# A change to a kernel

A Trainium2 kernel in Tile. Each change is traced through the code before it is run; then its result is given, and at the end why.

## The inputs

From the reference program:

~~~python
kernel_name = 'mk_adj_resnorm_d2_adj_512_bfedf4'
def setup_inputs(seed: int = 0):
    np.random.seed(seed)
    _w = jnp.asarray
    def _rec_inputs():
        import jax
        import jax.numpy as jnp
        _gk = jax.random.key(seed)
        x = -0.0003929 + 0.9999 * jax.random.normal(jax.random.fold_in(_gk, 1), (64, 256, 512), jnp.float32)
        _a = jax.random.bernoulli(jax.random.fold_in(_gk, 2), 0.125, (64, 256, 256))
        _a = jnp.logical_or(_a, jnp.swapaxes(_a, -1, -2))
        _a = jnp.logical_or(_a, jnp.eye(256, dtype=bool))
        _af = _a.astype(jnp.float32)
        _af = _af * jax.random.uniform(jax.random.fold_in(_gk, 3), (64, 256, 256), jnp.float32, 0.05, 1)
        adj = _af
        _nm = jnp.ones((64, 256), dtype=bool)
        nodemask = jnp.where(_nm, 1.0, 0.0).astype(jnp.float32)
        return x, adj, nodemask
    x, adj, nodemask = _rec_inputs()
    def _L0_gnn_setup():
        import jax, jax.numpy as jnp
        import numpy as np
        EPS = 1e-06
        key = jax.random.key(seed)
        k1, k2, k3 = jax.random.split(key, 3)
        B, N, F, O = (8, 4096, 512, 512)
        x = jax.random.normal(k1, (B, N, F), dtype=jnp.float32)
        adj = jax.random.uniform(k2, (B, N, N), dtype=jnp.float32)
        W = jax.random.normal(k3, (O, 2 * F), dtype=jnp.float32) * (1.0 / np.sqrt(2 * F))
        return {'x': x, 'adj': adj, 'W': W}
    _L0_gnn_all = _L0_gnn_setup()
    _L0_gnn_in = {k: v for k, v in _L0_gnn_all.items() if k in ('W', )}
    del _L0_gnn_all
    def _L1_gnn_setup():
        import jax, jax.numpy as jnp
        import numpy as np
        B, N, IN_DIM, ATT_DIM = (2, 8192, 512, 512)
        key = jax.random.key(seed)
        k1, k2, k3, k4 = jax.random.split(key, 4)
        X = jax.random.normal(k1, (B, N, IN_DIM), dtype=jnp.float32)
        adj = jax.random.uniform(k2, (B, N, N), dtype=jnp.float32)
        mask = jnp.ones((B, N), dtype=jnp.float32)
        Wqk = jax.random.normal(k3, (IN_DIM, 2 * ATT_DIM), dtype=jnp.float32) / np.sqrt(IN_DIM)
        Wv = jax.random.normal(k4, (IN_DIM, IN_DIM), dtype=jnp.float32) / np.sqrt(IN_DIM)
        return {'X': X, 'adj': adj, 'mask': mask, 'Wqk': Wqk, 'Wv': Wv}
    _L1_gnn_all = _L1_gnn_setup()
    _L1_gnn_in = {k: v for k, v in _L1_gnn_all.items() if k in ('Wqk', 'Wv', )}
    del _L1_gnn_all
    return {
        "x": x,
        "adj": adj,
        "nodemask": nodemask,
        "L0_gnn_W": _L0_gnn_in["W"],
        "L1_gnn_Wqk": _L1_gnn_in["Wqk"],
        "L1_gnn_Wv": _L1_gnn_in["Wv"],
    }
~~~

## The kernel

This version passes the check below. Lines that stand in the diff are not repeated here, as marked.

~~~python
# ... lines 1 to 5 stand in the diff
from concourse._compat import with_exitstack
from concourse.masks import make_identity
F32 = mybir.dt.float32
BF16 = mybir.dt.bfloat16
AF = mybir.ActivationFunctionType
OP = mybir.AluOpType
AX = mybir.AxisListType
P = 128
Q = 32
DEG_EPS = 1e-6
LN_EPS = 1e-5
A11, A21, A12, A22 = ((u, v) for u in range(2) for v in range(2))
S1, S2, S3, S4 = range(4)
class Side:
    def __init__(self, pool, name):
        self.pool, self.name = pool, name
        self.a = pool.tile([P, 2, 2, 2, 2, P], F32, name=name)
        self.s = self.i = None
    def open_sums(self):
        self.s = self.pool.tile([P, 2, 4, 2, P], F32, name=self.name + "_s")
        self.i = self.pool.tile([P, 4, 3, P], F32, name=self.name + "_i")
    def block(self, s, ks):
        return self.s[:, ks, s] if isinstance(s, int) else self.a[:, ks, s[0], :, s[1]]
    def chunk(self, s, k, e):
# ... lines 30 to 35 stand in the diff
    tc: tile.TileContext,
    x: bass.AP,
    x_t: bass.AP,
    adj: bass.AP,
    adj_t: bass.AP,
    mask_t: bass.AP,
    w_t: bass.AP,
    wqk_t: bass.AP,
    wv: bass.AP,
    out: bass.AP,
):
    nc = tc.nc
    B, N, F = x.shape
    A = wqk_t.shape[0] // 2
    NT, NF, NA = N // P, F // P, A // P
    H, HF = NF // 2, F // 2
    NP = B // 2
    assert NT == 2 and NF == 4 and B % 2 == 0
    inv_scale = 1.0 / float(A) ** 0.5
    nc.scalar.preload_act_table_set("natural_log_exp_and_others")
    const = ctx.enter_context(tc.tile_pool(name="const", bufs=1))
    pool = ctx.enter_context(tc.tile_pool(name="pool", bufs=1))
    small = ctx.enter_context(tc.tile_pool(name="small", bufs=4))
    psum = ctx.enter_context(tc.tile_pool(name="psum", bufs=1, space=bass.MemoryType.PSUM))
    dram = ctx.enter_context(tc.tile_pool(name="dram", bufs=2, space=bass.MemoryType.DRAM))
# ... lines 61 to 87 stand in the diff
    def load_adj(j):
        adjs[j] = pool.tile([P, 2, NT, N], F32, name="adj", bufs=2)
        for k in range(2):
            first(adjs[j][:, k], adj_t[2 * j + k].rearrange("(t p) i -> p t i", p=P))
    def load_rows(j):
        rows[j] = pool.tile([P, 2 * NT * F], F32, name="turn")[:, :2 * NT * N].rearrange(
            "p (k t n) -> p k t n", k=2, t=NT)
        for k in range(2):
            first(rows[j][:, k], adj[2 * j + k].rearrange("(t p) j -> p t j", p=P))
    def load_x(j):
        xs[j] = pool.tile([P, 2, NT, F], F32, name="x")
        for k in range(2):
            first(xs[j][:, k], x[2 * j + k].rearrange("(t p) f -> p t f", p=P))
    def load_xT(j):
        Xs[j] = Side(pool, "xT")
        for k in range(2):
            first(Xs[j].a[:, k].rearrange("p h e t n -> p (h e) (t n)"),
                   x_t[2 * j + k].rearrange("(c p) n -> p c n", p=P))
    w0 = const.tile([P, 2 * NF, F], F32, name="w0")
    w1 = const.tile([P, 2 * NF, F], F32, name="w1")
    setup = ExitStack()
    sp = setup.enter_context(tc.tile_pool(name="setup", bufs=1))
    wqk = sp.tile([P, 2 * NA, F], F32, name="wqk")
    for a in range(NA):
        src = wqk_t.rearrange("(h a p) f -> a p h f", p=P, h=2)[a]
        first(wqk.rearrange("p (h a) f -> a p h f", h=2)[a], src)
    w0_of = w_t.rearrange("(k h p) o -> k p h o", p=P, h=H)
    for k in (0, 2):
        first(w0[:, k * H:(k + 1) * H, :], w0_of[k])
    load_xT(0)
    for k in (3, 1):
        first(w0[:, k * H:(k + 1) * H, :], w0_of[k])
    load_adj(0)
    load_rows(0)
    load_x(0)
    mask_sb = const.tile([P, B, NT], F32, name="mask_sb")
    first(mask_sb, mask_t)
    first(w1[:, NF:, :], wv.rearrange("(c p) o -> p c o", p=P))
# ... lines 126 to 137 stand in the diff
               ones[:, None, :].to_broadcast([1, F // P, P]), start=True)
    for pair in banks:
        fill(pair)
    def weight_product(c, ps):
        def unit(a):
# ... lines 143 to 169 stand in the diff
        return sides
    def outer_sums(X, eng, ks=slice(0, 2)):
# ... lines 172 to 210 stand in the diff
        s = lambda r: X.i[:, r, n]
        lo, hi = w[:, :HF], w[:, HF:]
        fifth = []
# ... lines 214 to 263 stand in the diff
        def twice(ps, s, b, start=True):
            for k in range(2):
                mm(ps[:, k * HF:(k + 1) * HF], a[s][:, k], w[b][:, k], start=start and k == 0)
        def of(ps):
# ... lines 268 to 357 stand in the diff
        row = rows_w[j] = small.tile([P, P // Q, 2 * NT * Q], F32, name="row", bufs=1)
        d = rows_d.pop(j).rearrange("(a c) q -> a c q", c=Q)[:, :2 * NT, :]
# ... lines 360 to 437 stand in the diff
    def layer1(j, q, o, u, y):
# ... lines 439 to 479 stand in the diff
    pu, py, pf, pw = banks
    open1 = None
    late = None
    for j in range(NP):
# ... lines 484 to 490 stand in the diff
            load_adj(j)
            sumsA[j] = adj_sums(j)
        u, y, o = pf, py, pu
        ys[j] = pool.tile([P, 2, NT, F], F32, name="y")
        a1, a2, a3, a4, a5, a6, a7 = layer0(j, o, u, y)
        i = inner("P1", X, W0, pw[0], u, a1)
        k = inner("P5", X, W0, pw[1], y, a5)
        m = inner("P2", X, W0, pw[0], o, a2)
        p, q = pairs(u, X, S2, W0["T2"], a6), pairs(u, X, S3, W0["T3"], a7)
        r, s = pairs(y, X, S4, W0["B22"], a3), pairs(u, X, A22, W0["T4"], a4)
        if j == 0:
            f = weight_product(2, pu[0]) + weight_product(3, pu[1])
# ... lines 503 to 511 stand in the diff
            fetch_scores(j - 2)
# ... lines 513 to 543 stand in the diff
            k = inner("P2", Y, W1, y[0], o2, b2)
            run("s s j a b s j c d s j e k j g k f", s=s, j=jj, k=k, **g)
        if j + 1 < NP:
# ... lines 547 to 575 stand in the diff
    send_scores(j - 1)
    fetch_scores(j - 1)
    flush()
    sumsM[j] = adj_sums(j)
# ... lines 580 to 589 stand in the diff
    aggs[j] = late.tile([P, 2, NT, F], F32, name="agg")
    q = pool.tile([P, 2, NT, F], F32, name="y")[:, :, 0]
    b1, b2, b3, b4, b5, b6, b7, b8 = layer1(j, q, o, u, y)
    g = gather(sumsM.pop(j), T, aggs[j], pw[0], o[1], o[0])
    run("i a i b i c i d e f g", i=inner("P1", X, W1, pw[1], u, b1), **g)
    flush()
    vs[j] = [late.tile([P, NT, F], F32, name="v", bufs=2) for _ in range(2)]
    h, q = pairs(u, X, S2, W1["T2"], b6), pairs(u, X, S3, W1["T3"], b7)
    run("m h i h m h i h m q i q m q q i", m=inner("P2", X, W1, pw[1], o, b2), h=h, q=q,
        i=inner("P5", X, W1, pw[0], y, b5))
    b8()
    run("h h h h", h=pairs(u, X, A22, W1["T4"], b4))
    w = small.tile([P, 2, NT], F32, name="w", bufs=1)
    scale_scores(j, w)
    run("h h h h", h=pairs(y, X, S4, W1["B22"], b3))
    probs[j] = small.tile([P, 2, NT], F32, name="probs", bufs=2)
    for k in range(2):
        softmax_last(j, k, w, (pw, pu)[k])
    finish(j)
    flush()
def kernel(x, adj, nodemask, L0_gnn_W, L1_gnn_Wqk, L1_gnn_Wv):
    import numpy as np
    import concourse.bacc as bacc
    from concourse.bass_utils import run_bass_kernel_spmd
    B, N, F = x.shape
    nc = bacc.Bacc("TRN2", target_bir_lowering=False, num_devices=1, dynamic_dma_scratch_size=1024)
    given = {
        "x": np.ascontiguousarray(x),
        "x_t": np.ascontiguousarray(np.transpose(x, (0, 2, 1))),
        "adj": np.ascontiguousarray(adj),
        "adj_t": np.ascontiguousarray(np.transpose(adj, (0, 2, 1))),
        "mask_t": np.ascontiguousarray(np.transpose(np.reshape(nodemask, (B, N // P, P)), (2, 0, 1))),
        "w_t": np.ascontiguousarray(np.transpose(L0_gnn_W)),
        "wqk_t": np.ascontiguousarray(np.transpose(L1_gnn_Wqk)),
        "wv": np.ascontiguousarray(L1_gnn_Wv),
    }
    args = [nc.dram_tensor(n, a.shape, mybir.dt.from_np(a.dtype), kind="ExternalInput").ap()
            for n, a in given.items()]
    args.append(nc.dram_tensor("out", (B, N, F), F32, kind="ExternalOutput").ap())
    with tile.TileContext(nc) as tc:
        resnorm_kernel(tc, *args)
    r = run_bass_kernel_spmd(nc, [given], core_ids=[0])
    return r.results[0]["out"]
~~~

## The check

Each version is built for the chip and then run in the instruction-level simulator with its race detector on. The run must end, and the outputs must be finite and agree with the reference within bounds. A version can fail by a data race, a semaphore race, a deadlock, NaN or inf, wrong values, a read of memory that it has not written, or a refusal by the build. The simulator fills memory that was never written with NaN and refuses most reads of bytes that still belong to an earlier tile. Tile gives a tile its slot at its first write; tiles of one tag take their slots in the order in which the code first writes them, while other ready work may be reordered; a deadlock over slots is found when the kernel is built. The race detector takes semaphore waits and drains, with what follows from them, as order. Queue order serves between TensorE's matmuls and transposes, except in the row-tile case below; on another engine it does not order a compute instruction's write after an earlier compute instruction's read, whatever the distance. It also counts as data races, when nothing orders them, two engines on one PSUM bank and 32-partition quadrant, reads included; two matmuls from different row tiles of one tiling mode into one bank and quadrant; and two Pool instructions in which different Q7 cores both read or both write the same 16 partitions, the cores being counted from each operand's start partition. A wait on an engine's compute instruction covers its earlier compute instructions. Most reads of SBUF or PSUM bytes last written under another tensor's name are refused, padding included.

## Change 1, to the kernel above

~~~diff
--- before.py
+++ after.py
@@ -1,5 +1,5 @@
 from collections import deque
-from contextlib import ExitStack, nullcontext
+from contextlib import ExitStack
 import concourse.bass as bass
 import concourse.tile as tile
 from concourse import mybir
@@ -30,6 +30,17 @@
         return self.s[:, k, s, e] if isinstance(s, int) else self.a[:, k, s[0], e, s[1]]
     def first_row(self, k, e):
         return self.a[:, k, :, e, 0]
+class InOrder:
+    def __init__(self, tc, engine, clock, cost):
+        self.tc, self.engine, self.clock, self.cost, self.free = tc, engine, clock, cost, 0.0
+    def __getattr__(self, name):
+        def do(out, *args, **kwargs):
+            size = 1
+            for n in out.shape[1:]:
+                size *= n
+            self.free = max(self.free, self.clock[0]) + self.cost(name, size)
+            return self.tc.keep_in_program_order(getattr(self.engine, name)(out, *args, **kwargs))
+        return do
 @with_exitstack
 def resnorm_kernel(
     ctx: ExitStack,
@@ -61,27 +72,43 @@
     banks = [[psum.tile([P, F], F32, name=f"bank{2 * n + k}") for k in range(2)] for n in range(4)]
     (adjs, rows, xs, Xs, rdegs, sumsA, sumsM, owns, ys, zs, aggs, vs, x1Ts, scores, columns, rows_d, rows_w,
      probs) = ({} for _ in range(18))
-    late_work, spare = deque(), [0.0]
-    def tick(us):
-        spare[0] = min(spare[0] + us, 1.5)
-        while late_work and spare[0] > 0.0:
-            cost, work = late_work.popleft()
-            spare[0] -= cost
-            work()
-    def flush():
-        while late_work:
-            late_work.popleft()[1]()
-    def soon(us=0.7):
-        spare[0] -= us
+    clock, chains = [0.0], []
+    vec = InOrder(tc, nc.vector, clock, lambda name, n: 0.07 + n / 960)
+    act = InOrder(tc, nc.scalar, clock,
+                  lambda name, n: 0.07 + n / 1200 if name == "copy" else 0.2 + n / 1000)
+    gp = InOrder(tc, nc.gpsimd, clock, lambda name, n: 0.0)
+    room = {vec: 0.4, act: 0.3}
+    def queue(rank, name, *steps):
+        chains.append((rank, name, [clock[0]], deque(steps)))
+        chains.sort(key=lambda c: c[0])
+    def step(chain):
+        _, _, ready, steps = chain
+        eng, work = steps.popleft()
+        work()
+        ready[0] = eng.free + 0.3 if steps and steps[0][0] is not eng else 0.0
+        if not steps:
+            chains.remove(chain)
+    def tick():
+        while True:
+            for c in list(chains):
+                if c[2][0] <= clock[0] and c[3][0][0].free <= clock[0] + room[c[3][0][0]]:
+                    step(c)
+                    break
+            else:
+                return
+    def flush(*names):
+        while True:
+            c = next((c for c in chains if not names or c[1] in names), None)
+            if not c:
+                return
+            step(c)
     def run(order, **units):
         for name in order.split():
             units[name].pop(0)()
-    vector, places, tops = [None], [None], [None, None]
-    def behind(ins):
-        return tc.issue_after(ins) if ins else nullcontext()
+    places = [None]
     def mm(ps, a, b, start=False):
-        i = nc.tensor.matmul(ps, a, b, start=start, stop=True, skip_group_check=True)
-        tc.keep_in_program_order(i)
+        tc.keep_in_program_order(nc.tensor.matmul(ps, a, b, start=start, stop=True, skip_group_check=True))
+        clock[0] += 0.86 if ps.shape[-1] == F else 0.43
     def first(out, in_):
         return tc.keep_in_program_order(nc.sync.dma_start(out, in_))
     send = first
@@ -126,12 +153,12 @@
     ident = const.tile([P, P], F32, name="ident")
     make_identity(nc, ident)
     eps = const.tile([P, 1], F32, name="eps")
-    nc.vector.memset(eps, LN_EPS)
+    vec.memset(eps, LN_EPS)
     wide = [const.tile([P, Q], F32, name=f"wide{k}") for k in (0, 1)]
     for w in wide:
-        nc.vector.memset(w, 0.0)
+        vec.memset(w, 0.0)
     ones = const.tile([1, P], BF16, name="ones")
-    nc.vector.memset(ones, 1.0)
+    vec.memset(ones, 1.0)
     def fill(pair):
         for k in range(2):
             mm(pair[k].rearrange("p (a n) -> p a n", n=P), ones,
@@ -143,27 +170,28 @@
             def go():
                 mm(ps, wqk[:, a, c * P:(c + 1) * P], wqk[:, NA + a, :], start=(a == 0))
                 if a == NA - 1:
-                    nc.scalar.copy(w1[:, c, :], ps)
-                tick(0.85)
+                    act.copy(w1[:, c, :], ps)
+                tick()
             return go
         return [unit(a) for a in range(NA)]
-    def weight_sums(w, name):
+    def weight_sums(w, name, do):
         b11, b21, b12, b22 = (w[:, k * H:(k + 1) * H, :] for k in range(4))
         t1, t2, t4 = (const.tile([P, H, F], F32, name=f"{name}{k}") for k in (1, 2, 4))
         it = const.tile([P, 3, 3, HF], F32, name=f"{name}i")
         sides = {"B22": b22, "T2": t2, "T3": b12, "T4": t4}
-        nc.vector.tensor_sub(t1, b12, b11)
-        nc.vector.tensor_sub(t2, b22, t1)
-        nc.vector.tensor_sub(b12, b22, b12)
-        nc.vector.tensor_sub(t4, b21, t2)
+        sub = lambda *args: do(lambda: vec.tensor_sub(*args))
+        sub(t1, b12, b11)
+        sub(t2, b22, t1)
+        sub(b12, b22, b12)
+        sub(t4, b21, t2)
         both = w[:, :NF, :].rearrange("p (h e) f -> p h e f", h=2)
         for b, k in ((both, slice(0, 2)), (t1[:, None], slice(2, 3))):
             c11, c12, c21, c22 = (b[:, :, e, h * HF:(h + 1) * HF] for e in range(2) for h in range(2))
             i1, i2, i4 = (it[:, r, k] for r in range(3))
-            nc.vector.tensor_sub(i1, c12, c11)
-            nc.vector.tensor_sub(i2, c22, i1)
-            nc.vector.tensor_sub(c12, c22, c12)
-            nc.vector.tensor_sub(i4, c21, i2)
+            sub(i1, c12, c11)
+            sub(i2, c22, i1)
+            sub(c12, c22, c12)
+            sub(i4, c21, i2)
         for n, (p, b) in enumerate((("P1", b11), ("P2", b21), ("P5", t1))):
             sides[p] = {"B11": b[:, 0, :HF], "B21": b[:, 1, :HF], "B22": b[:, 1, HF:], "T3": b[:, 0, HF:],
                         "T1": it[:, 0, n], "T2": it[:, 1, n], "T4": it[:, 2, n]}
@@ -172,39 +200,46 @@
         if X.s is None:
             X.open_sums()
         a = lambda s: X.block(s, ks)
-        eng.tensor_add(a(S1), a(A21), a(A22))
-        eng.tensor_sub(a(S2), a(S1), a(A11))
-        eng.tensor_sub(a(S3), a(A11), a(A21))
-        eng.tensor_sub(a(S4), a(A12), a(S2))
-    def inner_sums(X, eng):
-        for ks, b in ((slice(0, 2), X.first_row), (slice(2, 3), lambda k, e: X.s[:, k, S1:S1 + 1, e])):
-            a11, a12, a21, a22 = (b(k, e) for k in range(2) for e in range(2))
-            i = [X.i[:, r, ks] for r in range(4)]
-            for to, op, c, d in ((i[0], OP.add, a21, a22), (i[1], OP.subtract, i[0], a11),
-                                 (i[2], OP.subtract, a11, a21), (i[3], OP.subtract, a12, i[1])):
-                tc.keep_in_program_order(eng.tensor_tensor(to, c, d, op=op))
+        return [(eng, lambda: eng.tensor_add(a(S1), a(A21), a(A22))),
+                (eng, lambda: eng.tensor_sub(a(S2), a(S1), a(A11))),
+                (eng, lambda: eng.tensor_sub(a(S3), a(A11), a(A21))),
+                (eng, lambda: eng.tensor_sub(a(S4), a(A12), a(S2)))]
+    def run_now(steps):
+        for _, work in steps:
+            work()
+    def inner_sums(X, eng, part):
+        if X.s is None:
+            X.open_sums()
+        ks, b = ((slice(0, 2), X.first_row), (slice(2, 3), lambda k, e: X.s[:, k, S1:S1 + 1, e]))[part]
+        a11, a12, a21, a22 = (b(k, e) for k in range(2) for e in range(2))
+        i = [X.i[:, r, ks] for r in range(4)]
+        for to, op, c, d in ((i[0], OP.add, a21, a22), (i[1], OP.subtract, i[0], a11),
+                             (i[2], OP.subtract, a11, a21), (i[3], OP.subtract, a12, i[1])):
+            eng.tensor_tensor(to, c, d, op=op)
     def adj_sums(j):
         a, s = adjs[j], pool.tile([P, 4, 2, P], F32, name="sa", bufs=2)
         a11, a21, a12, a22 = (a[:, :, t, h * P:(h + 1) * P] for t in range(2) for h in range(2))
-        nc.gpsimd.tensor_add(s[:, 0], a21, a22)
-        nc.gpsimd.tensor_sub(s[:, 1], s[:, 0], a11)
-        nc.gpsimd.tensor_sub(s[:, 2], a11, a21)
-        nc.gpsimd.tensor_sub(s[:, 3], a12, s[:, 1])
+        gp.tensor_add(s[:, 0], a21, a22)
+        gp.tensor_sub(s[:, 1], s[:, 0], a11)
+        gp.tensor_sub(s[:, 2], a11, a21)
+        gp.tensor_sub(s[:, 3], a12, s[:, 1])
         return {"A11": a11, "A12": a12, "A22": a22, "S1": s[:, 0], "S2": s[:, 1], "S3": s[:, 2], "S4": s[:, 3]}
     def mask_adj(j):
-        for k in range(2):
-            for t in range(NT):
-                nc.scalar.activation(adjs[j][:, k, t], adjs[j][:, k, t], AF.Copy,
-                                     scale=mask_sb[:, 2 * j + k, t:t + 1])
+        def mask(k, t):
+            act.activation(adjs[j][:, k, t], adjs[j][:, k, t], AF.Copy,
+                           scale=mask_sb[:, 2 * j + k, t:t + 1])
+        queue(4, "mask", *[(act, lambda k=k, t=t: mask(k, t)) for k in range(2) for t in range(NT)])
     def degrees(j):
         deg = small.tile([P, 2, NT], F32, name="deg")
+        rdeg = rdegs[j] = small.tile([P, 2, NT], F32, name="rdeg")
         r = rows.pop(j)
-        for k in range(2):
-            for t in range(NT):
-                nc.scalar.activation(r[:, k, t], r[:, k, t], AF.Copy, accum_out=deg[:, k, t:t + 1])
-        rdegs[j] = small.tile([P, 2, NT], F32, name="rdeg")
-        nc.vector.tensor_scalar(rdegs[j], deg, DEG_EPS, None, op0=OP.max)
-        nc.vector.reciprocal(rdegs[j], rdegs[j])
+        def degree(k, t):
+            act.activation(r[:, k, t], r[:, k, t], AF.Copy, accum_out=deg[:, k, t:t + 1])
+        def invert():
+            vec.tensor_scalar(rdeg, deg, DEG_EPS, None, op0=OP.max)
+            vec.reciprocal(rdeg, rdeg)
+        queue(3, "degrees", *[(act, lambda k=k, t=t: degree(k, t)) for k in range(2) for t in range(NT)],
+              (vec, invert))
     def inner(p, X, sides, w, q, done=lambda fifth: None):
         n, block = {"P1": (0, A11), "P2": (1, A12), "P5": (2, S1)}[p]
         b = sides[p]
@@ -214,50 +249,48 @@
         def first_two():
             mm(hi, s(0), b["T1"], start=True)
             mm(lo, X.chunk(block, 0, 0), b["B11"])
-            nc.scalar.copy(q[0][:, :HF], lo)
-            tick(0.85)
+            act.copy(q[0][:, :HF], lo)
+            tick()
         def second():
             mm(lo, s(1), b["T2"])
-            nc.scalar.copy(q[0][:, HF:], lo)
-            tick(0.43)
+            act.copy(q[0][:, HF:], lo)
+            tick()
         def third():
             mm(lo, s(2), b["T3"])
-            nc.scalar.copy(q[1].rearrange("p (h f) -> p h f", h=2),
+            act.copy(q[1].rearrange("p (h f) -> p h f", h=2),
                            lo[:, None, :].to_broadcast([P, 2, HF]))
             fifth.append(small.tile([P, HF], F32, name="fifth", bufs=3))
-            nc.scalar.copy(fifth[0], hi)
+            act.copy(fifth[0], hi)
             mm(q[0][:, :HF], X.chunk(block, 0, 1), b["B21"])
-            tick(0.85)
+            tick()
         def last_two():
             mm(q[1][:, :HF], X.chunk(block, 1, 1), b["T4"])
             mm(q[0][:, HF:], s(3), b["B22"])
             if p != "P2":
                 for k in range(2):
-                    vector[0] = nc.vector.tensor_add(q[k][:, HF:], q[k][:, HF:], fifth[0]).ins
-                soon(0.8)
+                    vec.tensor_add(q[k][:, HF:], q[k][:, HF:], fifth[0])
             done(fifth[0])
-            tick(0.85)
+            tick()
         return [first_two, second, third, last_two]
     def add_fifth(to, fifth):
-        return nc.vector.tensor_add(to, to, fifth[:, None, :].to_broadcast([P, 2, HF])).ins
+        return vec.tensor_add(to, to, fifth[:, None, :].to_broadcast([P, 2, HF]))
     def outer(ps, k, X, slot, b, done=None):
         def unit(e):
             def go():
                 mm(ps[k], X.chunk(slot, k, e), b[:, e])
                 if e == H - 1 and done:
                     done(k)
-                tick(0.85)
+                tick()
             return go
         return [unit(e) for e in range(H)]
     def sums_T(val):
         b11, b12, b21, b22 = (val[:, :, t, h * HF:(h + 1) * HF] for t in range(NT) for h in range(2))
         tv = pool.tile([P, 4, 2, HF], F32, name="tv")
         t1, t2, t3, t4 = (tv[:, r] for r in range(4))
-        nc.vector.tensor_sub(t1, b12, b11)
-        nc.vector.tensor_sub(t2, b22, t1)
-        nc.vector.tensor_sub(t3, b22, b12)
-        nc.vector.tensor_sub(t4, b21, t2)
-        soon(4.0)
+        vec.tensor_sub(t1, b12, b11)
+        vec.tensor_sub(t2, b22, t1)
+        vec.tensor_sub(t3, b22, b12)
+        vec.tensor_sub(t4, b21, t2)
         return {"B11": b11, "B21": b21, "B22": b22, "T1": t1, "T2": t2, "T3": t3, "T4": t4}
     def gather(a, w, dst, u, p5, p2):
         r11, r12, r21, r22 = (dst[:, :, t, h * HF:(h + 1) * HF] for t in range(NT) for h in range(2))
@@ -268,90 +301,86 @@
             return ps.rearrange("p (k f) -> p k f", k=2)
         def u1():
             twice(u, "A11", "B11")
-            nc.scalar.copy(r11, of(u))
-            tick(0.85)
+            act.copy(r11, of(u))
+            tick()
         def g2():
             twice(p2, "A12", "B21")
-            nc.vector.tensor_add(r11, of(p2), r11)
-            soon()
-            tick(0.85)
+            vec.tensor_add(r11, of(p2), r11)
+            tick()
         def g5():
             twice(p5, "S1", "T1")
-            tick(0.85)
+            tick()
         def u2():
             twice(u, "S2", "T2", start=False)
-            nc.scalar.copy(r12, of(u))
-            tick(0.85)
+            act.copy(r12, of(u))
+            tick()
         def u3():
             twice(u, "S3", "T3", start=False)
-            nc.scalar.copy(r22, of(u))
-            nc.vector.tensor_add(r22, of(p5), r22)
-            soon()
-            tick(0.85)
+            act.copy(r22, of(u))
+            vec.tensor_add(r22, of(p5), r22)
+            tick()
         def g3():
             twice(p5, "S4", "B22", start=False)
-            nc.vector.tensor_add(r12, of(p5), r12)
-            soon()
-            tick(0.85)
+            vec.tensor_add(r12, of(p5), r12)
+            tick()
         def u4():
             twice(u, "A22", "T4", start=False)
-            nc.scalar.copy(r21, of(u))
-            tick(0.85)
+            act.copy(r21, of(u))
+            tick()
         return dict(a=[u1], b=[g2], c=[g5], d=[u2], e=[u3], f=[g3], g=[u4])
     def layer_norm(src, mv, n):
+        rstd, shift = (small.tile([P, n], F32, name=x) for x in ("rstd", "shift"))
         def stats(t):
             st = small.tile([P, 6], F32, name="st")
-            nc.vector.bn_stats(st, src[:, t])
-            nc.vector.bn_aggr(mv[:, t], st)
-        def scale():
-            rstd = small.tile([P, n], F32, name="rstd")
-            nc.scalar.activation(rstd, mv[:, :, 1], AF.Ln, bias=eps)
-            nc.scalar.activation(rstd, rstd, AF.Exp, scale=-0.5)
-            shift = small.tile([P, n], F32, name="shift")
-            nc.vector.scalar_tensor_tensor(shift, mv[:, :, 0], -1.0, rstd, op0=OP.mult, op1=OP.mult)
-            for t in range(n):
-                nc.scalar.activation(src[:, t], src[:, t], AF.Identity, bias=shift[:, t:t + 1],
-                                     scale=rstd[:, t:t + 1])
-        return [(0.8, lambda t=t: stats(t)) for t in range(n)], [(0.2, scale)]
-    def norm0(j, after=None):
+            vec.bn_stats(st, src[:, t])
+            vec.bn_aggr(mv[:, t], st)
+        def factor():
+            act.activation(rstd, mv[:, :, 1], AF.Ln, bias=eps)
+            act.activation(rstd, rstd, AF.Exp, scale=-0.5)
+        def shifts():
+            vec.scalar_tensor_tensor(shift, mv[:, :, 0], -1.0, rstd, op0=OP.mult, op1=OP.mult)
+        def scale(t):
+            act.activation(src[:, t], src[:, t], AF.Identity, bias=shift[:, t:t + 1], scale=rstd[:, t:t + 1])
+        return [(vec, lambda t=t: stats(t)) for t in range(n)], [(act, factor), (vec, shifts)] + [
+            (act, lambda t=t: scale(t)) for t in range(n)]
+    def norm0(j):
         own, z, rdeg = owns[j], zs.pop(j), rdegs.pop(j)
         x1Ts[j] = Side(pool, "x1T")
-        work = []
-        def combine(k, t):
+        sq = []
+        def scaled(k, t):
             o = own[:, k, t]
-            with behind(after):
-                nc.vector.scalar_tensor_tensor(o, z[:, k, t], rdeg[:, k, t:t + 1], o, op0=OP.mult, op1=OP.add)
-            nc.vector.scalar_tensor_tensor(o, o, 0.0, xs[j][:, k, t], op0=OP.max, op1=OP.add)
+            vec.scalar_tensor_tensor(o, z[:, k, t], rdeg[:, k, t:t + 1], o, op0=OP.mult, op1=OP.add)
+        def residual(k, t):
+            o = own[:, k, t]
+            vec.scalar_tensor_tensor(o, o, 0.0, xs[j][:, k, t], op0=OP.max, op1=OP.add)
+        def turn(k, t):
+            if not sq:
+                sq.append(pool.tile([P, 2 * NT * F], F32, name="turn").rearrange(
+                    "p (b k c t q) -> p b k c t q", b=P // Q, k=2, c=NF, t=NT))
+            vec.transpose(sq[0][:, :, k, :, t].rearrange("p b c q -> p c b q"), own[:, k, t])
+        def place(r):
+            to = x1Ts[j].a.rearrange("f k h e t (a q) -> f (k h e t) a q", q=Q)
+            for n in r:
+                a, b = n // (P // Q), n % (P // Q)
+                send(to[b * Q:(b + 1) * Q, :, a],
+                     sq[0][a * Q:(a + 1) * Q, b].rearrange("p k c t q -> p (k c t) q"))
+        places[0] = place
         for k in range(2):
             mv = small.tile([P, NT, 2], F32, name="mv")
             stats, scale = layer_norm(own[:, k], mv, NT)
+            work = []
             for t in range(NT):
-                work += [(1.5, lambda k=k, t=t: combine(k, t)), stats[t]]
-            work += scale
-        if j < NP - 1:
-            work.append((0.0, lambda: late_work.extendleft(reversed(transpose_rows(j)))))
-        late_work.extend(work)
-    def transpose_rows(j):
-        sq = pool.tile([P, 2 * NT * F], F32, name="turn").rearrange(
-            "p (b k c t q) -> p b k c t q", b=P // Q, k=2, c=NF, t=NT)
-        to = x1Ts[j].a.rearrange("f k h e t (a q) -> f (k h e t) a q", q=Q)
-        def turn(k, t):
-            nc.vector.transpose(sq[:, :, k, :, t].rearrange("p b c q -> p c b q"), owns[j][:, k, t])
-        def place(r):
-            for n in r:
-                a, b = n // (P // Q), n % (P // Q)
-                send(to[b * Q:(b + 1) * Q, :, a], sq[a * Q:(a + 1) * Q, b].rearrange("p k c t q -> p (k c t) q"))
-        places[0] = place
-        return [(0.7, lambda k=k, t=t: turn(k, t)) for k in range(2) for t in range(NT)]
+                work += [(vec, lambda k=k, t=t: scaled(k, t)), (vec, lambda k=k, t=t: residual(k, t)), stats[t]]
+            turns = [(vec, lambda k=k, t=t: turn(k, t)) for t in range(NT)] if j < NP - 1 else []
+            queue(1, "norm", *work, *scale, *turns)
     def scale_scores(j, to):
-        nc.vector.scalar_tensor_tensor(to, scores.pop(j), inv_scale, mask_sb[:, 2 * j:2 * j + 2, :],
+        vec.scalar_tensor_tensor(to, scores.pop(j), inv_scale, mask_sb[:, 2 * j:2 * j + 2, :],
                                        op0=OP.mult, op1=OP.mult)
     def send_scores(j):
         w = columns[j] = wide[j % 2]
         scale_scores(j, w[:, :2 * NT].rearrange("p (k t) -> p k t", k=2))
         turned = small.tile([P, Q], F32, name="turned", bufs=2)
-        nc.vector.transpose(turned, w)
-        soon(0.4)
+        vec.transpose(turned, w)
         d = rows_d[j] = dram.tile([P, Q], F32, name="d")
         send(d, turned)
     def fetch_scores(j):
@@ -360,78 +389,73 @@
         send(row, d.rearrange("a c q -> a (c q)").partition_broadcast(P))
     def softmax(j):
         w, row = columns.pop(j), rows_w.pop(j)
-        top = small.tile([P, 2], F32, name="top")
+        top, total = (small.tile([P, 2], F32, name=x) for x in ("top", "total"))
         rk = row.rearrange("p a (k c) -> p k a c", k=2)
-        nc.vector.reduce_max(top, rk, axis=AX.XY, negate=True)
-        total = small.tile([P, 2], F32, name="total")
         p = probs[j] = small.tile([P, 2, NT], F32, name="probs", bufs=2)
-        for k in range(2):
-            nc.scalar.activation(rk[:, k], rk[:, k], AF.Exp, bias=top[:, k:k + 1],
-                                 accum_out=total[:, k:k + 1])
-            tops[1] = nc.scalar.activation(p[:, k], w[:, k * NT:(k + 1) * NT], AF.Exp, bias=top[:, k:k + 1]).ins
-        nc.vector.reciprocal(total, total)
-        tops[0] = nc.vector.tensor_tensor(p, p, total[:, :, None].to_broadcast([P, 2, NT]), op=OP.mult).ins
+        def exp(k):
+            act.activation(rk[:, k], rk[:, k], AF.Exp, bias=top[:, k:k + 1], accum_out=total[:, k:k + 1])
+            act.activation(p[:, k], w[:, k * NT:(k + 1) * NT], AF.Exp, bias=top[:, k:k + 1])
+        def divide():
+            vec.reciprocal(total, total)
+            vec.tensor_tensor(p, p, total[:, :, None].to_broadcast([P, 2, NT]), op=OP.mult)
+            finish(j)
+        queue(0, "softmax", (vec, lambda: vec.reduce_max(top, rk, axis=AX.XY, negate=True)),
+              (act, lambda: exp(0)), (act, lambda: exp(1)), (vec, divide))
     def finish(j):
         v, x1 = vs[j], owns.pop(j)
-        work = []
         def add(k, t):
-            nc.vector.scalar_tensor_tensor(v[k][:, t], v[k][:, t], probs[j][:, k, t:t + 1], x1[:, k, t],
-                                           op0=OP.mult, op1=OP.add)
-        def store(k):
+            vec.scalar_tensor_tensor(v[k][:, t], v[k][:, t], probs[j][:, k, t:t + 1], x1[:, k, t],
+                                     op0=OP.mult, op1=OP.add)
+        def last(k, scale):
+            scale()
             first(out[2 * j + k].rearrange("(t p) f -> p t f", p=P), v[k])
         for k in range(2):
             mv = small.tile([P, NT, 2], F32, name="mv")
             stats, scale = layer_norm(v[k], mv, NT)
+            work = []
             for t in range(NT):
-                work += [(0.7, lambda k=k, t=t: add(k, t)), stats[t]]
-            work += scale + [(0.0, lambda k=k: store(k))]
-        late_work.extend(work)
+                work += [(vec, lambda k=k, t=t: add(k, t)), stats[t]]
+            queue(2, "finish", *work, *scale[:-1], (act, lambda k=k, scale=scale: last(k, scale[-1][1])))
     def turn_last(X, x1, k, ps):
         for t in range(NT):
             for c in range(NF):
                 tc.keep_in_program_order(
                     nc.tensor.transpose(ps[t][:, c * P:(c + 1) * P], x1[:, k, t, c * P:(c + 1) * P], ident))
-            copy = nc.scalar.copy if t else nc.vector.tensor_copy
+            copy = act.copy if t else vec.tensor_copy
             copy(X.a[:, k, :, :, t].rearrange("p h e m -> p (h e) m"), ps[t].rearrange("p (c m) -> p c m", c=NF))
     def softmax_last(j, k, w, ps):
         wr = ps[0][:1, :N]
         for t in range(NT):
             tc.keep_in_program_order(nc.tensor.transpose(wr[:, t * P:(t + 1) * P], w[:, k, t:t + 1], ident))
         top = small.tile([1, 1], F32, name="top1", bufs=2)
-        nc.vector.reduce_max(top, wr, axis=AX.X, negate=True)
+        vec.reduce_max(top, wr, axis=AX.X, negate=True)
         e = small.tile([P, HF], F32, name="fifth", bufs=3)[:1]
         total = small.tile([1, 1], F32, name="total1", bufs=2)
-        nc.scalar.activation(e, wr, AF.Exp, bias=top, accum_out=total)
-        nc.vector.reciprocal(total, total)
-        nc.vector.tensor_scalar(e, e, total, None, op0=OP.mult)
+        act.activation(e, wr, AF.Exp, bias=top, accum_out=total)
+        vec.reciprocal(total, total)
+        vec.tensor_scalar(e, e, total, None, op0=OP.mult)
         for t in range(NT):
             tc.keep_in_program_order(
                 nc.tensor.transpose(ps[1][:, t:t + 1], e[:, t * P:(t + 1) * P], ident[:1, :1]))
-        nc.vector.tensor_copy(probs[j][:, k], ps[1][:, :NT])
+        vec.tensor_copy(probs[j][:, k], ps[1][:, :NT])
     def layer0(j, o, u, y):
         own, yt = owns[j], ys[j]
         def after_p1(fifth):
             for k in range(2):
-                nc.scalar.copy(own[:, k, 0], u[k])
+                act.copy(own[:, k, 0], u[k])
         def after_p2(fifth):
             for k in range(2):
-                with behind(tops[0]):
-                    nc.vector.tensor_add(own[:, k, 0], o[k], own[:, k, 0])
+                vec.tensor_add(own[:, k, 0], o[k], own[:, k, 0])
             add_fifth(own[:, :, 0, HF:], fifth)
-            soon(2.1)
         def after_p6(k):
-            nc.scalar.copy(yt[:, k, 0], u[k])
+            act.copy(yt[:, k, 0], u[k])
         def after_p7(k):
-            with behind(tops[1]):
-                nc.scalar.copy(yt[:, k, 1], u[k])
-            with behind(tops[0]):
-                vector[0] = nc.vector.tensor_add(yt[:, k, 1], y[k], yt[:, k, 1]).ins
-            soon()
+            act.copy(yt[:, k, 1], u[k])
+            vec.tensor_add(yt[:, k, 1], y[k], yt[:, k, 1])
         def after_p4(k):
-            nc.scalar.copy(own[:, k, 1], u[k])
+            act.copy(own[:, k, 1], u[k])
         def after_p3(k):
-            nc.vector.tensor_add(yt[:, k, 0], y[k], yt[:, k, 0])
-            soon()
+            vec.tensor_add(yt[:, k, 0], y[k], yt[:, k, 0])
         def after_p5(fifth):
             pass
         return after_p1, after_p2, after_p3, after_p4, after_p5, after_p6, after_p7
@@ -439,41 +463,38 @@
         agg = aggs[j]
         sc = scores[j] = small.tile([P, 2, NT], F32, name="scores", bufs=3)
         def dot(a, k, t):
-            nc.vector.scalar_tensor_tensor(a, a, 1.0, agg[:, k, t], op0=OP.mult, op1=OP.mult,
+            vec.scalar_tensor_tensor(a, a, 1.0, agg[:, k, t], op0=OP.mult, op1=OP.mult,
                                            accum_out=sc[:, k, t:t + 1])
-            soon()
         def after_p1(fifth):
             for k in range(2):
-                nc.scalar.copy(q[:, k], u[k])
+                act.copy(q[:, k], u[k])
         def after_p2(fifth):
             for k in range(2):
-                vector[0] = nc.vector.tensor_add(q[:, k], o[k], q[:, k]).ins
+                vec.tensor_add(q[:, k], o[k], q[:, k])
             add_fifth(q[:, :, HF:], fifth)
-            soon(2.1)
         def after_p6(k):
-            nc.scalar.copy(vs[j][k][:, 0], u[k])
+            act.copy(vs[j][k][:, 0], u[k])
         def after_p7(k):
-            nc.scalar.copy(vs[j][k][:, 1], u[k])
+            act.copy(vs[j][k][:, 1], u[k])
         def after_p5(fifth):
             for k in range(2):
-                nc.vector.tensor_add(vs[j][k][:, 1], y[k], vs[j][k][:, 1])
-            soon(1.4)
+                vec.tensor_add(vs[j][k][:, 1], y[k], vs[j][k][:, 1])
         def after_agg():
             for k in range(2):
                 dot(q[:, k], k, 0)
         def after_p4(k):
             dot(u[k], k, 1)
         def after_p3(k):
-            nc.vector.tensor_add(vs[j][k][:, 0], y[k], vs[j][k][:, 0])
-            soon()
+            vec.tensor_add(vs[j][k][:, 0], y[k], vs[j][k][:, 0])
         return after_p1, after_p2, after_p3, after_p4, after_p5, after_p6, after_p7, after_agg
     def pairs(ps, X, slot, b, done):
         return outer(ps, 0, X, slot, b, done) + outer(ps, 1, X, slot, b, done)
     wp = banks[2]
     run("m m m m n n n n", m=weight_product(0, wp[0]), n=weight_product(1, wp[1]))
-    W0 = weight_sums(w0, "t0_")
-    outer_sums(Xs[0], nc.vector)
-    inner_sums(Xs[0], nc.gpsimd)
+    W0 = weight_sums(w0, "t0_", lambda work: work())
+    run_now(outer_sums(Xs[0], vec))
+    inner_sums(Xs[0], gp, 0)
+    inner_sums(Xs[0], gp, 1)
     sumsA[0] = adj_sums(0)
     degrees(0)
     W1 = None
@@ -484,7 +505,7 @@
         if j == 1:
             setup.close()
             late = ctx.enter_context(tc.tile_pool(name="late", bufs=1))
-            W1 = weight_sums(w1, "t1_")
+            W1 = weight_sums(w1, "t1_", lambda work: queue(9, "w1", (vec, work)))
         X = Xs.pop(j)
         owns[j] = pool.tile([P, 2, NT, F], F32, name="own", bufs=3)
         if j > 0:
@@ -503,9 +524,11 @@
             run("i f k f i f k f i f k i f k f f", i=i, k=k, f=f)
         elif j == 1:
             run("i k i k i k i k", i=i, k=k)
+            flush("norm")
             places[0](range(16))
         else:
             run("f i f k", i=i, k=k, f=open1)
+            flush("norm")
             places[0](range(2))
             send_scores(j - 2)
             places[0](range(2, 5))
@@ -513,31 +536,29 @@
             places[0](range(5, 16))
             run("i f k f i f k i f k", i=i, k=k, f=open1)
         if j > 0:
+            flush("mask")
             sumsM[j - 1] = adj_sums(j - 1)
             load_x(j)
             if j + 1 < NP:
                 load_rows(j + 1)
-        run("m p p m p p", m=m, p=p)
+        run("m p p m", m=m, p=p)
         if j > 1:
-            with tc.issue_after(vector[0]):
-                softmax(j - 2)
-            soon(1.5)
-            finish(j - 2)
-        run("m q q q q m", m=m, q=q)
+            softmax(j - 2)
+        run("p p m q q q q m", m=m, p=p, q=q)
         if j > 0:
-            with tc.issue_after(vector[0]):
-                outer_sums(x1Ts[j - 1], nc.vector)
-                inner_sums(x1Ts[j - 1], nc.gpsimd)
-            soon(3.4)
+            Y = x1Ts.pop(j - 1)
+            inner_sums(Y, gp, 0)
+            queue(1, "sums", *outer_sums(Y, vec), (vec, lambda: inner_sums(Y, gp, 1)))
         run("r r r r", r=r)
         T = sums_T(ys[j])
+        if 0 < j < NP - 1:
+            degrees(j + 1)
         zs[j] = pool.tile([P, 2, NT, F], F32, name="z")
         g = gather(sumsA.pop(j), T, zs[j], pw[1], y[1], y[0])
         if j == 0:
             run("s s a b s c d s e g f", s=s, **g)
         else:
             u2, o2, y2 = o, pf, y
-            Y = x1Ts.pop(j - 1)
             aggs[j - 1] = late.tile([P, 2, NT, F], F32, name="agg")
             b1, b2, b3, b4, b5, b6, b7, b8 = layer1(j - 1, ys[j][:, :, 0], o2, u2, y2)
             jj = inner("P1", Y, W1, pw[0], u2, b1)
@@ -547,29 +568,28 @@
             load_xT(j + 1)
             if j == 0:
                 load_rows(1)
-        flush()
+                degrees(1)
+            run_now(outer_sums(Xs[j + 1], gp))
+            inner_sums(Xs[j + 1], gp, 0)
+            inner_sums(Xs[j + 1], gp, 1)
+        flush("finish", "sums", "degrees", "w1")
         if j > 0:
             vs[j - 1] = [late.tile([P, NT, F], F32, name="v", bufs=2) for _ in range(2)]
-        mask_adj(j)
-        if j + 1 < NP:
-            outer_sums(Xs[j + 1], nc.gpsimd)
-            inner_sums(Xs[j + 1], nc.gpsimd)
-            degrees(j + 1)
-        if j > 0:
             T = sums_T(owns[j - 1])
             g = gather(sumsM.pop(j - 1), T, aggs[j - 1], pw[0], o2[1], o2[0])
             h, q = pairs(u2, Y, S2, W1["T2"], b6), pairs(u2, Y, S3, W1["T3"], b7)
             n = inner("P5", Y, W1, pw[1], y2, b5)
             open1 = pairs(u2, Y, A22, W1["T4"], b4) + pairs(y2, Y, S4, W1["B22"], b3)
             run("k h h n k", k=k, h=h, n=n)
-            norm0(j, vector[0])
+            norm0(j)
+            mask_adj(j)
             run("h h a n b q d q n c q e q p n g p f", h=h, n=n, q=q, p=open1, **g)
-            flush()
             b8()
             py, pu = pu, py
         else:
             norm0(0)
-            flush()
+            mask_adj(0)
+            flush("norm")
     j = NP - 1
     X = x1Ts[j]
     run("f f f f f f", f=open1)
@@ -580,10 +600,10 @@
     T = sums_T(owns[j])
     for k in range(2):
         turn_last(X, owns[j], k, (pf, pw)[k])
-        outer_sums(X, nc.vector, slice(k, k + 1))
-    inner_sums(X, nc.gpsimd)
+        run_now(outer_sums(X, vec, slice(k, k + 1)))
+    inner_sums(X, gp, 0)
+    inner_sums(X, gp, 1)
     softmax(j - 1)
-    finish(j - 1)
     for pair in (pf, pw):
         fill(pair)
     u, o, y = pf, pu, py
~~~

### Trace

**Step 1. The diff in order.**
- Imports: `nullcontext` is dropped. `InOrder` wraps an engine, adds a modelled cost to `free`, and keeps each instruction in program order.
- `late_work/tick(us)/soon/behind` become `chains`, `queue`, `step`, `tick()`, `flush(*names)`. `mm` advances `clock[0]` by 0.86 for F columns, else 0.43.
- Memsets go to `vec`. `weight_product` copies go to `act`.
- `weight_sums(w, name, do)` hands each subtraction to `do`. Tiles touched are `t1_1`, `t1_2`, `t1_4`, `t1_i` in `const`, and in-place blocks of `w1`.
- `outer_sums` returns steps. `inner_sums` is split in two parts. `adj_sums` goes to `gp`.
- `mask_adj`, `degrees`, `layer_norm`, `norm0`, `softmax` and `finish` become queued chains.
- `inner`, `gather`, `layer0` and `layer1` lose `soon` and `behind`.
- Main loop: W1 sums are queued at j == 1 with rank 9, flushes are named, and `outer_sums`, `degrees` and `mask_adj` move.
- Tail: `run_now`, split `inner_sums`, and `finish` called from `softmax`.

**Step 2. The wrapper.** Does `__getattr__` break `room = {vec: 0.4, act: 0.3}`? Hashing looks on the class, and all five fields are set in `__init__`. `do` takes `out` first, and each printed call passes it so. `gp` is never a chain's engine: "sums" uses `(vec, lambda: inner_sums(Y, gp, 1))`, so `room` has each key it needs.

**Step 3. Chain bookkeeping.** Can `chains.remove(chain)` take the wrong chain? The finished one has an empty deque and the rest do not, so equality finds only itself. The sort is stable, so the twelve one-step "w1" chains keep their order.

**Step 4. W0.** `weight_sums(w0, "t0_", lambda work: work())` issues everything before j = 0. Its readers come later in the code.

**Step 5. W1: who writes it before its first read?** At j == 1, `W1 = weight_sums(w1, "t1_", lambda work: queue(9, "w1", (vec, work)))` only queues. The first reader is `jj = inner("P1", Y, W1, pw[0], u2, b1)`, run by `run("s s j a b s j c d ...")`. The call that forces the chain, `flush("finish", "sums", "degrees", "w1")`, stands after that run. Between the two, only `flush("norm")` and `flush("mask")` occur. So only `tick()` can issue the sums in time, when `vec.free <= clock + 0.4`.
The first unit does `mm(hi, s(0), b["T1"], start=True)`, and T1 is `it[:, 0, 0]`. It is written by the fifth queued step, `sub(i1, c12, c11)`. Steps 1 to 4 have 1024 elements, 1.137 each. Does the clock allow five steps?

**Step 6. vec.free when j = 1 starts.** Let T = 0 be the clock after j = 0's last unit, `g3`.
- `g3` adds `r12` (512 elements, 0.603) after its matmuls, so free is at least 0.60.
- `degrees(1)` is flushed: two four-element instructions, giving 0.75.
- `norm0(0)` then `flush("norm")`, with no matmul between. For each k: four 512-element instructions 2.413, statistics 0.297, shift 0.072, two turns 1.207, so 3.99; two of them make 7.98.

Thus `vec.free` = 8.73 with the clock at 0. Then "w1" is queued.

**Step 7. Ticks through j = 1.**
- `run("i k i k i k i k")`: each inner is 0.86 + 0.43 + 0.86 + 0.86 = 3.01. Clock 6.02. The P1 and P5 fifth additions (4 × 0.337) move free to 10.08. No tick issues w1.
- `m p p m`: clock 9.03, limit 9.43. Nothing.
- `p`: clock 9.89, limit 10.29. w1 step 1, free 11.21. `p`: limit 11.15, nothing. `m`: clock 11.61, step 2, free 12.75.
- `q`: clock 12.47, step 3, free 13.89. `q`: 13.33, `after_p7` adds 0.603, free 14.49. `q`: 14.19, limit 14.59, step 4, free 15.63. `q`: 15.05, `after_p7`, free 16.23.
- `m`: 15.91, `after_p2` adds three times 0.603, free 18.04.
- "sums" is now queued at rank 1, ahead of rank 9. `r r r r`: at 17.63 `after_p3` gives 18.64; at 18.49 the tick takes the first "sums" step, free 19.25; at 19.35 `after_p3` gives 19.95, over the limit of 19.75.
- `T = sums_T(ys[j])` issues four 0.603 instructions, free 22.36.
- `s s`: clocks 20.21 and 21.07, limits 20.61 and 21.47. Nothing.

The next unit is `j`. Four w1 steps have been issued and the fifth has not.

**Step 8. Could a small counting error rescue it?** The closest miss is 0.06, at limit 11.15 against 11.21. Even were w1 issued without gaps, mandatory work before `j` reaches 10.08 + 1.21 + 1.81 + 1.21 + 2.41 + 4.55 = 21.27, and the four rank-1 "sums" steps (2.41) stand before step 5, so the limit of 21.47 would be passed. P1's later units also need steps 6 to 8, all before the flush. The emission count is plain Python and does not depend on the scheduler.

**Step 9. What the matmul meets.** `t1_i` is `const.tile([P, 3, 3, HF], ...)` with no writer earlier in the code when `mm(hi, s(0), b["T1"])` is traced. Dependencies follow access history, so a later subtraction cannot become that read's producer; it would be ordered as a write after it. The operand is memory never written under that tile's name. Were that tolerated, it would carry NaN fill into `hi`.

**Step 10. The remaining places.** Is Y ready for `jj`? P1 and P2 read `X.i[:, r, 0:2]`, and `inner_sums(Y, gp, 0)` writes those at once; "sums" is flushed before P5, S2 and S3 are used. `norm0` is flushed under "norm" before `places[0]` sends the rows. The mask is flushed before `sumsM[j - 1] = adj_sums(j - 1)`. `degrees(j + 1)` is flushed well before `norm0(j + 1)`. `finish` is flushed before the new `vs[j - 1]` tiles are made. The P5 sides of W1 come after the w1 flush. No second fault shows in these.

**Step 11. Weighing.** The unwritten `t1_i` at j = 1 is certain on every schedule, since code order fixes it. NaN or a build complaint would be another face of the same read. The forecast is a read of never-written memory.

Verdict before the run: it reads memory that it has not written, or goes out of bounds (chance of passing: 7 in 100).

### Result

The version read memory that it had not written, or went out of bounds.

~~~text
RuntimeError: Attempt to read data for sbuf tensor t1_i_368 (id: 56) accessed memory that's uninitialized
~~~

## Trying a fix

Steps 5, 7 and 9 found it: `t1_i_368` is the `t1_i` tile that `jj` reads as `T1`. The queue must empty before `jj` is traced. The late `flush` has a like gap: `finish` is queued only by `softmax`, which it omits.

~~~diff
--- before.py
+++ after.py
@@ -562,4 +562,5 @@
             aggs[j - 1] = late.tile([P, 2, NT, F], F32, name="agg")
             b1, b2, b3, b4, b5, b6, b7, b8 = layer1(j - 1, ys[j][:, :, 0], o2, u2, y2)
+            flush("w1")
             jj = inner("P1", Y, W1, pw[0], u2, b1)
             k = inner("P2", Y, W1, y[0], o2, b2)
@@ -573,5 +574,5 @@
             inner_sums(Xs[j + 1], gp, 0)
             inner_sums(Xs[j + 1], gp, 1)
-        flush("finish", "sums", "degrees", "w1")
+        flush("softmax", "finish", "sums", "degrees")
         if j > 0:
             vs[j - 1] = [late.tile([P, NT, F], F32, name="v", bufs=2) for _ in range(2)]
~~~

All twelve subtractions now precede the first `W1` matmul in code, so each read has its writer. No tile is added, and later passes keep almost the same order. An unfinished `softmax` now queues and drains its `finish` chains before the next `v` tiles. The remaining risk is a fault in later pairs that the first refusal hid, such as a race in the reordered chains. Chance of passing: 82 in 100.

The patched version passed the check.

The run confirms that the two hunks together build and pass; it was not run on a chip. The first cures the fault. "The queue must empty" is too strong: the last four w1 steps serve only P5, traced after the late flush, so forcing them early gives up some of their spreading by `tick()`. Naming "softmax" closes a possible gap; no run tested that hunk alone. That `finish` is queued only by `softmax` holds inside the loop; the tail also calls `finish(j)` directly.

## Why change 1 failed

The check refuses most reads of never-written memory, this matmul's operand included, and Tile can make only an earlier write in the code the producer of a read. Before the change, `weight_sums` issued each `nc.vector.tensor_sub` during the call at j == 1, ahead of any `W1` matmul.

A chip would be harmed (not run): by the code, the matmul multiplies by whatever those bytes hold, and the subtraction comes later in the code.

The trace in hindsight. Step 7 decided it, on the prices of step 6; the recount agrees with both.

Step 10 claims too much: "`finish` is flushed before the new `vs[j - 1]` tiles are made". Inside the loop `finish` is queued only by `divide`, the last step of the "softmax" chain, which the failing flush did not name. A softmax chain still pending there would escape with its finish; whether one was pending was not counted, and no run shows it. The patched version closes this with `flush("softmax", "finish", "sums", "degrees")`.

The result settles step 9's doubt: the refusal came before any NaN.

To carry over. When a change puts a tile's writes on a queue that is drained later, find the first read in code order and make sure that its writes are issued before it, by a flush or by a count of the ticks. Check too that a flush by name covers chains that are queued only by a step of another chain.
